# A change to a kernel

A Trainium2 kernel in Tile. Each change is traced through the code before it is run; then its result is given, and at the end why.

## The inputs

From the reference program:

~~~python
kernel_name = 'mk_gnn_resnorm_d1_gnn_r8_3df9fb'
_drawn_inputs = setup_inputs
def setup_inputs(seed: int=0):
    np.random.seed(seed)
    _w = jnp.asarray
    def _rec_inputs():
        import jax
        import jax.numpy as jnp
        _gk = jax.random.key(seed)
        x = -0.0006008 + 1.001 * jax.random.normal(jax.random.fold_in(_gk, 1), (6250, 128), jnp.float32)
        src = jax.random.randint(jax.random.fold_in(_gk, 2), (100000,), 0, 6250, jnp.int32)
        dst = jax.random.randint(jax.random.fold_in(_gk, 3), (100000,), 0, 6250, jnp.int32)
        _o = jnp.argsort(dst, stable=True)
        src = src[_o]
        dst = dst[_o]
        edge_attr_128 = 0.000167468 + 1.0002 * jax.random.normal(jax.random.fold_in(_gk, 11), (100000, 128), jnp.float32)
        return (x, src, dst, edge_attr_128)
    x, src, dst, edge_attr_128 = _rec_inputs()
    def _L0_gnn_setup():
        import jax, jax.numpy as jnp
        import numpy as np
        N_NODES = 2500
        N_EDGES = 40000
        D = 128
        LN_EPS = 1e-05
        key = jax.random.key(seed)
        k1, k2, k3, k4 = jax.random.split(key, 4)
        x = jax.random.normal(k1, (N_NODES, D), dtype=jnp.float32)
        edge_index = jax.random.randint(k2, (2, N_EDGES), 0, N_NODES, dtype=jnp.int64)
        edge_attr = jax.random.normal(k3, (N_EDGES, D), dtype=jnp.float32)
        W = jax.random.normal(k4, (3 * D, D), dtype=jnp.float32) / np.sqrt(3 * D)
        b = jnp.zeros((D,), dtype=jnp.float32)
        gamma = jnp.ones((D,), dtype=jnp.float32)
        beta = jnp.zeros((D,), dtype=jnp.float32)
        return {'x': x, 'edge_index': edge_index, 'edge_attr': edge_attr, 'W': W, 'b': b, 'gamma': gamma, 'beta': beta}
    _L0_gnn_all = _L0_gnn_setup()
    _L0_gnn_in = {k: v for k, v in _L0_gnn_all.items() if k in ('W', 'b', 'gamma', 'beta')}
    del _L0_gnn_all
    return {'x': x, 'src': src, 'dst': dst, 'edge_attr_128': edge_attr_128, 'L0_gnn_W': _L0_gnn_in['W'], 'L0_gnn_b': _L0_gnn_in['b'], 'L0_gnn_gamma': _L0_gnn_in['gamma'], 'L0_gnn_beta': _L0_gnn_in['beta']}
def setup_inputs(seed=0):
    import zlib
    import numpy as np
    out = dict(_drawn_inputs(seed))
    spreads = {'L0_gnn_b': (0.0, 0.1), 'L0_gnn_gamma': (1.0, 0.2), 'L0_gnn_beta': (0.0, 0.1)}
    factors = {}
    for name, (base, spread) in spreads.items():
        noise = np.random.default_rng([zlib.crc32(name.encode()), seed]).standard_normal(out[name].shape)
        drawn = base * np.exp(spread * noise) if base else spread * noise
        out[name] = jnp.asarray(drawn.astype(out[name].dtype))
    for name, factor in factors.items():
        out[name] = (out[name] * factor).astype(out[name].dtype)
    return out
~~~

## The kernel

This version passes the check below. Parts that the changes do not touch are left out, as marked.

~~~python
from contextlib import ExitStack
import concourse.bass as bass
import concourse.tile as tile
from concourse import mybir
from concourse._compat import with_exitstack
from concourse.masks import make_identity
F32 = mybir.dt.float32
BF16 = mybir.dt.bfloat16
F16 = mybir.dt.float16
I32 = mybir.dt.int32
AF = mybir.ActivationFunctionType
ALU = mybir.AluOpType
AX = mybir.AxisListType
P = 128
D = 128
LN_EPS = 1e-5
N = 6250
E = 100000
TILES = 782
LAST = E - (TILES - 1) * P
NB, BN = 50, 125
RUN = 8
NPAD = 6400
PT = 4
WN = 42
TABLES = [(0, 512), (0, 1536), (0, NPAD)]
PIECES = 196
TABLE_FROM = [0, 13, 45, PIECES]
HALF = PIECES // 2
BANKS = {"hp": 2, "sel": 3, "tr": 1}
SPLITS = [(168, 4, 320, [8, 12, 24, 44, 44, 36]),
          (124, 3, 192, [42, 42, 40]),
          (124, 3, 192, [42, 42, 40]),
          (124, 3, 192, [42, 42, 40]),
          (80, 2, 128, [40, 40]),
          (80, 2, 128, [40, 40]),
# ... lines 37 to 44 stand in the diff
PG_AT = 192
XG = 4
ROW = 132
ACW = 130
MAGIC = 12582912.0
BIG = 1.0e4
TINY = 1.0e-12
def first_tiles():
    out = [0]
    for n, _, _, _ in SPLITS:
        out.append(out[-1] + n)
    assert out[-1] == TILES
    return out
def dram_ap(t, offset, ap):
    return bass.AP(tensor=t.tensor, offset=t.offset + offset, ap=ap)
def col_bc(t, n):
    return t.unsqueeze(2).to_broadcast([t.shape[0], t.shape[1], n])
def row_bc(t, n):
    return t.unsqueeze(1).to_broadcast([t.shape[0], n, t.shape[1]])
def flat(t):
    return t.rearrange("p t d -> p (t d)")
def fast_path(ctx, tc, io, bad_d, found):
    nc = tc.nc
    first_tile = first_tiles()
    const = ctx.enter_context(tc.tile_pool(name="const", bufs=1))
    dram = ctx.enter_context(tc.tile_pool(name="dram", bufs=1, space=bass.MemoryType.DRAM))
    psum = ctx.enter_context(tc.tile_pool(name="psum", bufs=1, space=bass.MemoryType.PSUM))
# ... lines 72 to 78 left out
    sorted_d = [dram.tile([NB * k * P + n * P, ROW], F32, name=f"sorted{s}")
                for s, (n, k, _, _) in enumerate(SPLITS)]
    tabs = ctx.enter_context(tc.tile_pool(name="tabs", bufs=1))
    place_pool = ctx.enter_context(tc.tile_pool(name="place", bufs=1))
    edge = ctx.enter_context(tc.tile_pool(name="edge", bufs=2))
    early = ExitStack()
    setup = early.enter_context(tc.tile_pool(name="setup", bufs=1))
    proj_pool = early.enter_context(tc.tile_pool(name="proj", bufs=2))
# ... lines 87 to 101 left out
    dst0_i = setup.tile([1, BY_PE, PT * P], I32, name="dst0_i")
    DG = 2
    held = {}
    def edge_feats(q):
        t0 = q * PT
        g = min(DG, PIECES - q)
        eT = edge.tile([P, DG * PT * P], F32, name="eT", bufs=3)
        for n in ([(0, g)] if q else [(i, 1) for i in range(g)]):
            c0, c1 = n[0] * PT * P, min((n[0] + n[1]) * PT * P, (TILES - t0) * P)
            nc.sync.dma_start(eT[:, c0:c1], io["eT"][:, t0 * P + c0:t0 * P + c1])
# ... lines 112 to 126 left out
    nc.scalar.dma_start(dst0_i, dram_ap(io["dstC"], 0, [[BY_PE * PT * P, 1], [PT * P, BY_PE],
# ... lines 128 to 147 left out
    spare_i = setup.tile([P, TMAX], I32, name="spare_i")
    nc.gpsimd.iota(spare_i, pattern=[[P, TMAX]], base=0, channel_multiplier=1)
# ... lines 150 to 156 left out
    before = const.tile([P, P], BF16, name="before")
# ... lines 158 to 162 left out
    spare = const.tile([P, TMAX], F32, name="spare")
    part_w = const.tile([P, 1], F32, name="part_w")
    over_w = const.tile([P, 2], F32, name="over_w")
    def constants():
# ... lines 167 to 170 left out
        nc.vector.tensor_scalar(before, iota_row, part, None, op0=ALU.is_gt)
        nc.vector.tensor_scalar(minus_h, ident, -1.0, None, op0=ALU.mult)
    def more_constants():
        nc.vector.tensor_copy(ident_h, ident)
        nc.vector.tensor_copy(ident_f16, ident)
        nc.vector.tensor_scalar(over_w[:, 0:1], part, WN - 0.5, float(WN), op0=ALU.is_gt,
                                op1=ALU.mult)
        nc.vector.tensor_scalar(over_w[:, 1:2], part, 2 * WN - 0.5, float(WN), op0=ALU.is_gt,
                                op1=ALU.mult)
        nc.vector.tensor_tensor(part_w, part, over_w[:, 0:1], op=ALU.subtract)
        nc.vector.tensor_tensor(part_w, part_w, over_w[:, 1:2], op=ALU.subtract)
    def late_constants():
        nc.vector.tensor_scalar(minus_f16, ident, -1.0, None, op0=ALU.mult)
        nc.vector.tensor_scalar(twice_f16, ident, 2.0, None, op0=ALU.mult)
# ... lines 185 to 188 left out
    def clean():
        nc.scalar.copy(flat(empty), none[:, 0:1].to_broadcast([P, RUN * ROW]))
        nc.scalar.copy(empty[:, :, D], none[:, 1:2].to_broadcast([P, RUN]))
    def clear(s, p0, n, queue):
        _, k, f, _ = SPLITS[s]
# ... lines 194 to 204 left out
    def signs():
        with tc.manual_schedule(engines={mybir.EngineType.Pool}):
            nc.gpsimd.tensor_scalar(gamma_r, gamma_r, 0.0, 2.0, op0=ALU.is_ge, op1=ALU.mult)
# ... lines 208 to 210 left out
        nc.scalar.copy(sgn, spread)
    def weights(j0, j1):
        nc.vector.tensor_reduce(wsum[:, j0:j1], w3[:, j0:j1, :], axis=AX.X, op=ALU.add)
        nc.vector.tensor_scalar(wmean[:, j0:j1], wsum[:, j0:j1], 1.0 / D, None, op0=ALU.mult)
        for j in range(j0, j1):
            nc.vector.scalar_tensor_tensor(w[:, j, :], w3[:, j, :], wmean[:, j:j + 1], sgn,
                                           op0=ALU.subtract, op1=ALU.mult)
# ... lines 218 to 220 left out
    def weights_pool(j):
        nc.gpsimd.tensor_scalar(wmean[:, j:j + 1], wsum[:, j:j + 1], 1.0 / D, None, op0=ALU.mult)
        nc.gpsimd.tensor_tensor(w[:, j, :], w3[:, j, :], wmean[:, j:j + 1].to_broadcast([P, D]),
                                op=ALU.subtract)
        nc.gpsimd.tensor_tensor(w[:, j, :], w[:, j, :], sgn, op=ALU.mult)
    xb0 = setup.tile([P, 3, D], BF16, name="xb0")
    def first_rows():
        ps = psum.tile([P, XG, P], F32, name="tr", bufs=BANKS["tr"])[:, 0, :]
        nc.tensor.matmul(ps, x0, w[:, 1, :], start=True, stop=True, skip_group_check=True)
        yield
        for i in range(3):
            nc.scalar.copy(xb0[:, i, :], ps)
            if i < 2:
                yield
                nc.tensor.matmul(ps, minus_h, xb0[:, i, :], start=False, stop=True,
                                 skip_group_check=True)
        yield
    def biases():
        nc.vector.tensor_reduce(wsum[:, 3:4], b_bc.unsqueeze(1), axis=AX.X, op=ALU.add)
        nc.vector.tensor_scalar(wmean[:, 3:4], wsum[:, 3:4], 1.0 / D, None, op0=ALU.mult)
        nc.vector.scalar_tensor_tensor(bias, b_bc, wmean[:, 3:4], sgn, op0=ALU.subtract,
                                       op1=ALU.mult)
# ... lines 243 to 246 left out
    def source_blocks(t0, t1, part=None):
        c = slice(t0, t1)
        if part != 1:
            source_rows(c)
        if part != 0:
            source_places(t0, t1, c)
    def source_rows(c):
        nc.vector.tensor_copy(src_f[:, c], src_i[:, c])
        nc.vector.tensor_scalar(sloc[:, c], src_f[:, c], 0.5, 1.0 / NB, op0=ALU.add, op1=ALU.mult)
        nc.vector.tensor_scalar(sloc[:, c], sloc[:, c], -0.5, MAGIC, op0=ALU.add, op1=ALU.add)
        nc.vector.tensor_scalar(sloc[:, c], sloc[:, c], -MAGIC, None, op0=ALU.add)
        nc.vector.scalar_tensor_tensor(bkt[:, c], sloc[:, c], -float(NB), src_f[:, c],
                                       op0=ALU.mult, op1=ALU.add)
        nc.vector.tensor_copy(bkt_h[:, c], bkt[:, c])
    def source_places(t0, t1, c):
        nc.vector.tensor_scalar(src_f[:, c], bkt[:, c], 0.5, -0.25, op0=ALU.mult, op1=ALU.add)
        nc.vector.tensor_scalar(src_f[:, c], src_f[:, c], MAGIC, None, op0=ALU.add)
        nc.vector.tensor_scalar(src_f[:, c], src_f[:, c], -MAGIC, None, op0=ALU.add)
        for s, (_, k, _, _) in enumerate(SPLITS):
            u0, u1 = max(t0, first_tile[s]), min(t1, first_tile[s + 1])
            if u0 < u1:
                nc.vector.scalar_tensor_tensor(bkt[:, u0:u1], src_f[:, u0:u1],
                                               2.0 * k * P - 2.0, bkt[:, u0:u1],
                                               op0=ALU.mult, op1=ALU.add)
# ... lines 271 to 273 left out
    bad = const.tile([P, 8], F32, name="bad")
    nc.vector.memset(bad, 0.0)
    ones_f = const.tile([P, 1], F32, name="ones_f")
    nc.vector.memset(ones_f, 1.0)
    drel = setup.tile([HALF, 2, PT * P], BF16, name="drel")
    minus0 = setup.tile([HALF, 2], F32, name="minus0")
    drel0 = setup.tile([1, BY_PE, PT * P], BF16, name="drel0")
    minus00 = setup.tile([1, BY_PE], F32, name="minus00")
    def first_windows(h0, h1):
        for h in range(h0, h1):
            if h < DIRECT:
                nc.scalar.copy(drel0[:, h, :], dst0_i[:, h, :])
                continue
            if h == DIRECT:
                nc.scalar.mul(minus00, dst0_i[:, :, 0], -1.0)
            nc.scalar.activation(drel0[:, h, :], dst0_i[:, h, :], AF.Identity,
                                 bias=minus00[:, h:h + 1])
    def windows():
        nc.scalar.mul(minus0, dst_i[:, :, 0], -1.0)
        for h in range(2):
            nc.scalar.activation(drel[:, h, :], dst_i[:, h, :], AF.Identity,
                                 bias=minus0[:, h:h + 1])
        nc.scalar.dma_start(drel_d.rearrange("(p h) e -> p (h e)", h=2), flat(drel))
    def check_windows():
# ... lines 298 to 305 stand in the diff
        nc.vector.tensor_scalar(ends[:, :, 0], ends[:, :, 0], 0.0, None, op0=ALU.is_lt)
        nc.vector.tensor_scalar(ends[:, :, 1], ends[:, :, 1], WN - 0.5, None, op0=ALU.is_gt)
        for h in range(2):
            nc.vector.tensor_tensor(bad[:HALF, h:h + 1], ends[:, h, 0:1], ends[:, h, 1:2],
                                    op=ALU.add)
    base_f = setup.tile([1, PIECES], F32, name="base_f")
    base_t = setup.tile([1, PIECES], F32, name="base_t")
    base_c = const.tile([1, PIECES], I32, name="base_c")
    pieces_of = list(zip(TABLE_FROM, TABLE_FROM[1:]))
    def bases(k):
        if 0 in k:
            nc.vector.tensor_copy(base_f, base_i)
        for i in k:
            (q0, q1), (lo, hi) = pieces_of[i], TABLES[i]
            nc.vector.tensor_scalar(base_t[:, q0:q1], base_f[:, q0:q1], float(lo), float(hi - WN),
                                    op0=ALU.max, op1=ALU.min)
            nc.vector.tensor_scalar(base_c[:, q0:q1], base_t[:, q0:q1], -float(lo), None,
                                    op0=ALU.add)
    def check_bases():
        nc.vector.tensor_tensor(base_t, base_t, base_f, op=ALU.not_equal)
        nc.vector.tensor_reduce(bad[0:1, 3:4], base_t.unsqueeze(1), axis=AX.X, op=ALU.add)
    xa = tabs.tile([P, NB, 3 * D], BF16, name="xa")
# ... lines 328 to 333 left out
    def project(g, k):
        nonlocal n_banks
        t0 = g * XG
        m = XG if k == 1 else min(XG, NB - t0)
# ... lines 338 to 340 left out
        ps = psum.tile([P, XG, P], F32, name=name, bufs=BANKS[name])
        for j in range(m):
            nc.tensor.matmul(ps[:, j, :], xT[:, j * P:(j + 1) * P], w[:, min(k, 1), :],
                             start=j == 0, stop=j == m - 1, skip_group_check=True)
        yield
        full = ps[:, :m, :]
        if k == 0:
            o = [xa[:, t0:t0 + m, i * D:(i + 1) * D] for i in range(3)]
            nc.vector.tensor_tensor(full, full, row_bc(bias, m), op=ALU.add)
            yield
# ... lines 351 to 353 left out
        for i in range(2):
            nc.scalar.copy(o[i], full)
            if g == 0 and k == 1:
                store_part(xb_t, i)
            yield
            nc.tensor.matmul(full, minus_h, o[i], start=False, stop=True, skip_group_check=True)
            yield
        if g == 0 and k == 1:
            nc.scalar.copy(o[2], full)
            store_part(xb_t, 2)
            yield
# ... lines 365 to 369 left out
        yield
# ... lines 371 to 377 left out
        if k == 2:
            nc.sync.dma_start(
                dram_ap(xb_d[2], t0 * D, [[NB * D, P], [NPAD * D, 3], [1, m * D]]),
                xb_t[:, :, :m, :].rearrange("p i t d -> p i (t d)"))
        yield
    room = [const.tile([P, NB], F32, name=f"room{s}") for s in range(len(SPLITS))]
    place_i = const.tile([P, TILES], I32, name="place_i")
    for r in room:
        nc.vector.memset(r, -1.0)
    def places(s, t0, T):
        cap = SPLITS[s][1] * P
        oh = place_pool.tile([P, NB, TMAX], BF16, name="oh")
        sc = place_pool.tile([P, NB, TMAX], F16, name="sc")
        far = place_pool.tile([P, NB, TMAX], F16, name="far")
        oh_v, sc_v, far_v = [
            bass.AP(tensor=t.tensor, offset=t.offset, ap=[list(t.ap[0]), [T, NB], [1, T]])
            for t in (oh, sc, far)]
        early = t0 < sum(SPLITS[0][3][:3])
        parts = [(0, NB)] if early else [(0, NB // 2), (NB // 2, NB)]
        for b0, b1 in parts:
            nc.vector.tensor_tensor(oh_v[:, b0:b1, :], row_bc(bkt_h[:, t0:t0 + T], b1 - b0),
                                    col_bc(iota_p[:, b0:b1], T), op=ALU.is_equal)
            yield
        for b0, b1 in parts:
            nc.vector.tensor_tensor_scan(flat(sc_v[:, b0:b1, :]), flat(oh_v[:, b0:b1, :]),
                                         zero_p.to_broadcast([P, (b1 - b0) * T]),
                                         sc_v[:, b0 - 1, T - 1:T] if b0 else 0.0,
                                         op0=ALU.add, op1=ALU.max)
            yield
        end = place_pool.tile([P, NB + 1], F32, name="end")
        nc.vector.memset(end[:, 0:1], 0.0)
        nc.vector.tensor_copy(end[:, 1:], sc_v[:, :, T - 1])
        cnt = place_pool.tile([P, NB], BF16, name="cnt")
        nc.vector.tensor_tensor(cnt, end[:, 1:], end[:, :NB], op=ALU.subtract)
        yield
        ps = counts
        nc.tensor.matmul(ps[:, 0:NB], before, cnt, start=True, stop=True)
# ... lines 415 to 422 stand in the diff
            if not early:
                nc.scalar.activation(flat(sc_v[:, b0:b1, :]), flat(sc_v[:, b0:b1, :]), AF.Square)
            yield
        if early:
            nc.vector.tensor_tensor(sc_v, sc_v, oh_v, op=ALU.mult)
        pos_t = place_pool.tile([P, TMAX], F32, name="pos")
        pos = pos_t[:, :T]
        if t0 == 0:
            nc.vector.tensor_tensor(far_v, far_v, sc_v, op=ALU.add)
            nc.vector.tensor_reduce(pos, far_v.rearrange("p b t -> p t b"), axis=AX.X, op=ALU.add)
            yield
        else:
            yield
            sums = counts
            if early:
                terms = [(ident_f16, sc_v, 0), (ident_f16, far_v, 0)]
            else:
                terms = [(ident_f16, sc_v, 0), (minus_f16, sc_v, 1), (twice_f16, far_v, 0)]
            for k, (wt, v, back) in enumerate(terms):
                for b in range(0, NB, PG):
                    c0, c1 = b * T, min(b + PG, NB) * T
                    skip = back if b == 0 else 0
                    row = bass.AP(tensor=v.tensor, offset=v.offset + c0 + skip - back,
                                  ap=[list(v.ap[0]), [1, c1 - c0 - skip]])
                    nc.tensor.matmul(sums[:, skip:c1 - c0], wt, row,
                                     start=(k == 0 and b == 0),
                                     stop=(k == len(terms) - 1 and b + PG >= NB),
                                     skip_group_check=True)
            yield
# ... lines 452 to 472 stand in the diff
        nc.vector.tensor_scalar(n, room[0], SPLITS[0][2] - 0.5, None, op0=ALU.is_gt)
        nc.vector.tensor_reduce(bad[:, 4:5], n.unsqueeze(1), axis=AX.X, op=ALU.max)
    def check_room(s):
        for s, r in [(s, room[s])]:
            _, k, f, _ = SPLITS[s]
            n = place_pool.tile([P, NB], F32, name="n_edges")
            nc.vector.tensor_scalar(n, r, 1.0, None, op0=ALU.add)
            lo = place_pool.tile([P, NB], F32, name="lo")
            nc.vector.tensor_scalar(lo, n, float(f), None, op0=ALU.is_lt)
            nc.vector.scalar_tensor_tensor(lo, n, float(k * P), lo, op0=ALU.is_gt, op1=ALU.add)
            red = place_pool.tile([P, 1], F32, name="red")
            nc.vector.tensor_reduce(red, lo.unsqueeze(1), axis=AX.X, op=ALU.max)
            nc.vector.tensor_tensor(bad[:, 2:3], bad[:, 2:3], red, op=ALU.add)
    def flags():
        found.append(nc.values_load(
            bad_d[0:1, 0:1], min_val=0, max_val=1 << 20,
            skip_runtime_bounds_check_because="a sum of small counts"))
    def all_checks():
        nc.tensor.matmul(counts[0:1, 0:8], ones_f, bad, start=True, stop=True)
        bad_n = const.tile([1, 1], F32, name="bad_n")
        nc.vector.tensor_reduce(bad_n, counts[0:1, 0:8].unsqueeze(1), axis=AX.X, op=ALU.add)
        nc.vector.tensor_copy(bad_d, bad_n)
    HS, HG = 9, 3
    hs_of = [const.tile([P, HG * PT, ROW], F32, name=f"hs{i}") for i in range(HS // HG)]
# ... lines 497 to 499 left out
    def fill(q, n):
        r, t0 = q % HS, q * PT
        m = min(n * PT, TILES - t0)
        j = r % HG * PT
        nc.scalar.copy(hs_of[r // HG][:, j:j + m, D], sloc[:, t0:t0 + m])
    def edge_loads(q):
        if q % DG or q >= PIECES:
            return
        t0 = q * PT
        g = min(DG, PIECES - q)
        if ("eT", q // DG) not in held:
            edge_feats(q)
        db = edge.tile([P, DG * PT * P], BF16, name="db", bufs=3)
        if q >= BY_PE:
            c1 = g * PT * P
            nc.sync.dma_start(
                db[:, :c1], dram_ap(drel_d, t0 * P, [[0, P], [1, c1]]))
        held[q // DG] = (held.pop(("eT", q // DG)), db)
    def edge_window(q):
        if q >= PIECES or q < DIRECT:
            return
        k = sum(q >= x for x in TABLE_FROM[1:])
        base = nc.values_load(base_c[0:1, q:q + 1], engines=[mybir.EngineType.SP],
                              min_val=0, max_val=TABLES[k][1] - TABLES[k][0] - WN,
                              skip_runtime_bounds_check_because="kept inside the table")
        win = edge.tile([P, D], BF16, name="win", bufs=6)
        i = nc.sync.dma_start(win[:3 * WN, :], xb_d[k][:, bass.ds(base, WN), :])
        held["win", q] = win
        return i
    def hot_row(q):
        db = psum.tile([P, PT * P], F32, name="sel", bufs=BANKS["sel"])
        nc.tensor.matmul(db, ones_h[0:1, :], drel0[0:1, q, :], start=True, stop=True)
        held["row", q] = db
    def edge_hot(q):
        if q >= PIECES:
            return
        m = min(PT, TILES - q * PT)
        c0 = q % DG * PT * P
        db = held[q // DG][1][:, c0:c0 + m * P]
        if q < BY_PE:
            if ("row", q) not in held:
                hot_row(q)
            db = held.pop(("row", q))
        oh = edge.tile([P, PT * P], BF16, name="ohd", bufs=3)
        nc.vector.tensor_scalar(oh[:, :m * P], db, part if q < DIRECT else part_w, None,
# ... lines 545 to 550 stand in the diff
        eT = held[q // DG][0][:, c0:c0 + m * P]
        oh, win = held.pop(("oh", q)), held.pop(("win", q), None)
        hp = psum.tile([P, PT, P], F32, name="hp", bufs=2)
        for j in range(m):
# ... lines 555 to 560 stand in the diff
                for i in range(3):
                    pe(nc.tensor.matmul(hp[:, j, :], oh[:, at], xb0[:, i, :], start=False,
                                        stop=j == m - 1 and i == 2, skip_group_check=True))
                continue
# ... lines 565 to 577 stand in the diff
    def scatters(n, tied):
        total, seen, at = sum(c for _, c in done), 0, []
        for i, c in done:
            seen += c
            while len(at) < n and seen * n >= (len(at) + 1) * total:
                at.append(i)
        done.clear()
        for k, (s, q, j) in enumerate(waiting[:n]):
            t = q * PT + j
            parts = P if t < TILES - 1 else LAST
            i = nc.gpsimd.indirect_dma_start(
                out=sorted_d[s][:, :],
                out_offset=bass.IndirectOffsetOnAxis(ap=place_i[:parts, t:t + 1], axis=0),
                in_=hs_all[q % HS][:parts, j, :], in_offset=None,
            )
            if tied:
                tc.add_manual_dep(i.ins, at[k].name, written, reason="rows behind products")
            tc.declare_no_dep(i.ins, group=f"scatter{s}", reason="rows of different edges")
            tc.add_to_no_dep_group(f"scatter{s}", i.ins)
            if q < EARLY:
                tc.declare_no_dep(i.ins, group="clear", reason="see check_early")
                tc.add_to_no_dep_group("early", i.ins)
        del waiting[:n]
    late = {}
    def open_late():
        early.close()
# ... lines 604 to 610 left out
        for _ in range(BANKS["sel"]):
            sel = psum.tile([P, PT, P], F32, name="sel", bufs=BANKS["sel"])
            nc.tensor.matmul(flat(sel), ones_h, row_bc(ones_h, PT), start=True, stop=True)
    KMAX = 2 * max(k for _, k, _, _ in SPLITS)
# ... lines 615 to 619 left out
    def cuts():
        t = beta2
        nc.vector.tensor_tensor(g2, gamma_bc, sgn, op=ALU.mult)
        nc.vector.tensor_scalar(t, g2, 1.0e-30, None, op0=ALU.max)
        nc.vector.reciprocal(rg, t)
        nc.vector.tensor_tensor(t, rg, beta_bc, op=ALU.mult)
        nc.vector.tensor_scalar(t, t, -1.0, BIG, op0=ALU.mult, op1=ALU.min)
# ... lines 627 to 629 left out
        nc.vector.tensor_reduce(bad[:, 5:6], t.unsqueeze(1), axis=AX.X, op=ALU.max)
# ... lines 631 to 636 left out
    def acc_scale(i0, i1):
# ... lines 638 to 641 left out
        for i in range(i0, i1):
            b0, m = i * AB, min(AB, NB - i * AB)
            nc.vector.tensor_tensor(acc[:, b0:b0 + m, 0:D], acc[:, b0:b0 + m, 0:D],
                                    row_bc(late["rg"], m), op=ALU.mult)
# ... lines 646 to 654 left out
    class Pairs:
        def __init__(self, turn, s, p, n):
# ... lines 657 to 660 left out
            self.groups = [(j0, min(m, self.k - j0)) for j0 in range(0, self.k, m)]
# ... lines 662 to 671 left out
        def turn(self):
            self.ohn = late["blk"].tile([P, KMAX, P], BF16, name="ohn", bufs=2)
            half = self.ohe.bitcast(BF16)
            for j0, m in [(0, self.k)]:
                tr = psum.tile([P, PT, P], F32, name="tr", bufs=BANKS["tr"]).bitcast(BF16)
                tr = tr.rearrange("p t (h d) -> p (t h) d", h=2)
                for j in range(m):
                    pe(nc.tensor.transpose(tr[:, j, :], half[:, j0 + j, 1::2], ident_h))
                self.tr = tr
        def turned(self):
            nc.scalar.copy(self.ohn[:, :self.k, :], self.tr[:, :self.k, :])
        def seed(self, g):
            j0, m = self.groups[g]
            self.sel[g] = psum.tile([P, PT, P], F32, name="sel", bufs=BANKS["sel"])
            nc.scalar.copy(self.sel[g][:, :m, :], self.hl[:, j0:j0 + m, 0:D])
        def pick(self, g):
            j0, m = self.groups[g]
            if g in self.sel:
                sel = self.sel[g]
            else:
                name = "hp" if (g + self.p * len(self.groups)) % 2 else "sel"
                sel = psum.tile([P, PT, P], F32, name=name, bufs=BANKS[name])
                nc.tensor.matmul(sel[:, :m, :], ident, self.hl[:, j0:j0 + m, 0:D], start=True,
                                 stop=False, skip_group_check=True)
                self.sel[g] = sel
            for j in range(m):
                b = self.block(j0 + j)
                for i in range(3):
                    pe(nc.tensor.matmul(sel[:, j, :], self.ohn[:, j0 + j, :],
                                        xa[:, b, i * D:(i + 1) * D], start=False,
                                        stop=j == m - 1 and i == 2, skip_group_check=True))
        def square(self, g):
            blk, m = late["blk"], self.groups[g][1]
# ... lines 705 to 712 left out
        def root(self, g):
            m = self.groups[g][1]
            self.rstd[g] = late["blk"].tile([P, PT], F32, name="rstd", bufs=4)
            nc.vector.reciprocal(self.rstd[g][:, :m], self.std[g][:, :m])
        def scale(self, g):
            j0, m = self.groups[g]
            rstd = self.rstd[g]
            for j in range(m):
                nc.vector.scalar_tensor_tensor(self.msg[:, j0 + j, 0:D], self.sel[g][:, j, :],
                                               rstd[:, j:j + 1], cut, op0=ALU.mult, op1=ALU.max)
# ... lines 723 to 731 left out
        def add(self, i=0):
# ... lines 733 to 738 left out
    class Unit:
# ... lines 740 to 744 left out
        def load(self):
            self.hl = late["blk"].tile([P, KMAX, ROW], F32, name="hl", bufs=4)
            for i in range(self.n):
                j0 = i * self.kp
                nc.sync.dma_start(flat(self.hl[:, j0:j0 + self.kp, :]),
# ... lines 750 to 764 left out
        def turned(self):
            nc.scalar.copy(self.ohn[:, :self.k, :], self.tr[:, :self.k, :])
        def seed(self, g, engine):
            j0, m = g * self.kp, self.kp
            name = "hp" if (self.p0 + g) % 4 == 3 else "sel"
            sel = psum.tile([P, PT, P], F32, name=name, bufs=BANKS[name])
            if engine is nc.scalar:
                nc.scalar.copy(sel[:, :m, :], self.hl[:, j0:j0 + m, 0:D])
            else:
                nc.tensor.matmul(sel[:, :m, :], ident, self.hl[:, j0:j0 + m, 0:D], start=True,
                                 stop=False, skip_group_check=True)
            self.sel[g] = sel
        def pick(self, g, engine=None):
            j0, m = g * self.kp, self.kp
            self.seed(g, engine)
            sel = self.sel[g]
            for j in range(m):
                b = 2 * (self.p0 + g) + j % 2
                for i in range(3):
                    nc.tensor.matmul(sel[:, j, :], self.ohn[:, j0 + j, :],
# ... lines 785 to 803 left out
        def scale(self, g):
            for j in range(self.kp):
                jj = g * self.kp + j
                nc.vector.scalar_tensor_tensor(self.msg[:, jj, 0:D], self.sel[g][:, j, :],
                                               self.rstd[:, jj:jj + 1], cut, op0=ALU.mult,
                                               op1=ALU.max)
        def sums(self, g):
            if (self.p0 + g) % 2:
                pa_t = psum.tile([P, PT, P], F32, name="hp", bufs=BANKS["hp"])
# ... lines 813 to 826 left out
        def begin(self, engine):
# ... lines 828 to 830 left out
            engine.tensor_tensor(self.y, acc[:, b0:b0 + m, 0:D], row_bc(g2, m), op=ALU.mult)
        def stats(self):
            self.total = late["fin"].tile([P, FN], F32, name="total", bufs=4)
            for j in range(self.m):
                nc.vector.scalar_tensor_tensor(self.y[:, j, :], beta_p,
                                               acc[:, self.b0 + j, D:D + 1], self.y[:, j, :],
                                               op0=ALU.mult, op1=ALU.add,
# ... lines 838 to 848 left out
        def norm(self):
# ... lines 850 to 853 left out
            nc.vector.scalar_tensor_tensor(self.shift[:, :m], self.total[:, :m], -1.0 / D,
                                           self.frstd[:, :m], op0=ALU.mult, op1=ALU.mult)
        def end(self, last=None):
# ... lines 857 to 862 left out
            elif last is None:
                nc.gpsimd.tensor_tensor(y, y, col_bc(self.frstd[:, :m], D), op=ALU.mult)
                nc.gpsimd.tensor_tensor(y, y, col_bc(self.shift[:, :m], D), op=ALU.add)
            else:
                for j in range(m):
                    nc.vector.tensor_scalar(y[:, j, :], y[:, j, :], self.frstd[:, j:j + 1],
                                            self.shift[:, j:j + 1], op0=ALU.mult, op1=ALU.add)
            nc.sync.dma_start(io["out"][:, self.b0 * D:(self.b0 + m) * D], flat(y))
    n_split = len(SPLITS)
    def run(g, n=1):
        for _ in range(n):
            next(g, None)
    n_step = 8
    pieces = []
    for s in range(n_split):
        t = first_tile[s]
        for T in SPLITS[s][3]:
            pieces.append((t / PT, places(s, t, T), T, s))
            t += T
        assert t == first_tile[s + 1]
    order = ExitStack()
    order.enter_context(tc.manual_schedule(engines={
        mybir.EngineType.PE, mybir.EngineType.DVE, mybir.EngineType.Activation,
        mybir.EngineType.SP}))
    def warm_up(n):
        for _ in range(n):
            ps = psum.tile([P, PT, P], F32, name="hp", bufs=2)
            nc.tensor.matmul(flat(ps), ones_h, row_bc(ones_h, PT), start=True, stop=True)
    warm_up(6)
    constants()
    weight_sums(1)
    first_windows(0, 1)
    signs()
    weight_sums(2)
    with tc.manual_schedule(engines={mybir.EngineType.Pool}):
        weights_pool(1)
        weights_pool(2)
    warm_up(2)
    hot_row(0)
    source_blocks(0, n0)
# ... lines 903 to 940 stand in the diff
    n_todo = len(todo)
    others = {1: lambda: (bases(range(1, len(TABLES))), late_loads(), clean()),
              8: lambda: source_blocks(8 * n0, 316), 16: lambda: source_blocks(316, 472),
              24: lambda: source_blocks(472, 628), 32: lambda: source_blocks(628, TILES),
              2: late_constants, 4: lambda: weights(0, 1), 5: biases,
              0: lambda: source_blocks(n0, 8 * n0), 10: check_early, 36: check_windows,
              37: check_bases, 38: cuts, 44: lambda: open_late()}
    x_at = {24 + i: i for i in range(n_xs)}
    s_at = {40: (0, 4), 41: (4, 7), 42: (7, 10), 43: (10, n_xs)}
    steps_at = {}
    free = 10
    for n, (want, g, T, s) in enumerate(pieces):
        if n == 0:
            continue
        if n == 1:
            at_slots = [0] * 5
        elif n == 2:
            at_slots = [1, 1, 2, 3, 3, 3, 4, 4]
        elif n == 3:
            at_slots = [4, 5, 5, 6, 6, 7, 8, 8, 8, 9, 9]
        else:
            at_slots = [int(free + i * T / 42) for i in (0, 1, 2, 3, 4, 5, 5, 6, 7, 8, 9)]
            free += T / 42 * 10
# ... lines 964 to 981 left out
    def second(step):
        return lambda x: step(x) if len(x.groups) > 1 else None
    def single(step):
        return lambda x: step(x) if len(x.groups) == 1 else None
    def lone(step):
        return second(lambda x: step(x) if x.n == 1 else None)
    def twin(step):
        return second(lambda x: step(x) if x.n > 1 else None)
    FLOW = [(15, twin(lambda x: x.add(1))), (14, twin(lambda x: x.add(0))),
            (14, lone(lambda x: x.add())), (11, second(lambda x: (x.root(1), x.scale(1)))),
# ... lines 992 to 994 left out
            (8, second(lambda x: x.pick(1))), (6, second(lambda x: x.pick(0))),
            (5, single(lambda x: x.pick(0))),
            (7, second(lambda x: x.seed(1))), (5, second(lambda x: x.seed(0))),
            (3, single(lambda x: (x.turned(), x.seed(0)))),
            (9, second(lambda x: x.square(1))), (7, lambda x: x.square(0)),
            (4, second(lambda x: x.turned())), (2, lambda x: x.turn()),
# ... lines 1001 to 1003 left out
    def work(n):
        nonlocal n_steps
        for _ in range(n):
# ... lines 1007 to 1011 left out
                    load_pairs(*pairs[i // 4])
                    continue
                if off == 0:
                    at_work[i // 4] = Pairs(i // 4, *pairs[i // 4])
                step(at_work[i // 4])
            n_steps += 1
    LEAD, ENDQ, ENDS = 6, 1, 0
    LAG = 5
    due = [(first_tile[s] // PT + LAG, 4 * first_item[s - 1]) for s in range(1, n_split)]
    q, at0 = due[-1]
    due.append((q + (TILES // PT + ENDQ - q) * 2 * TWINS // (NB // 2), at0 + 4 * TWINS))
    due.append((-(-TILES // PT) + ENDQ, len(pairs) * 4 + ENDS))
    def steps_due(q):
        for (q0, n0), (q1, n1) in zip(due, due[1:]):
            if q0 <= q < q1:
                return n0 + (n1 - n0) * (q - q0) // (q1 - q0)
        return 0
    cleared = {s: 0 for s in range(n_split)}
    def clear_pairs(s, n):
        for p0 in range(cleared[s], min(cleared[s] + n, NB // 2)):
            i = clear(s, p0, 1, nc.sync)
            if s == 0:
# ... lines 1034 to 1040 stand in the diff
        for i in range(slots):
            q = p0 + i
            for g in groups:
                run(g)
            while ahead <= min(q + 4, 3 + q + q // 3):
                edge_loads(ahead)
                edge_window(ahead)
# ... lines 1048 to 1054 stand in the diff
                run(g)
            n = steps_due(q + 1) - n_steps
            work(min(n, 1))
            if q >= DIRECT:
                evict(s, q)
            if not TIE[0] <= q < TIE[1]:
                scatters(len(waiting), False)
            for g in steps_at.pop(q, []):
                run(g)
            work(n - 1)
            if TIE[0] < q < TIE[1]:
                scatters(len(waiting) - PT, True)
            if s == 0:
                if todo and q >= DIRECT and q % 4 != 3:
                    groups = groups[-5:] + [project(*todo.pop(0))]
                    run(groups[-1])
                    if n_todo - len(todo) in loads:
                        load_x(*loads.pop(n_todo - len(todo)))
                clear_pairs(0, 2 if i > 1 else 0)
            if q in x_at:
                acc_load(x_at[q])
            if q in others:
# ... lines 1077 to 1189 left out
G_NODES = 8
def general_path(ctx, tc, io):
# ... lines 1192 to 1195 left out
    const = ctx.enter_context(tc.tile_pool(name="g_const", bufs=1))
    dram = ctx.enter_context(tc.tile_pool(name="g_dram", bufs=1, space=bass.MemoryType.DRAM))
    psum = ctx.enter_context(tc.tile_pool(name="g_psum", bufs=2, space=bass.MemoryType.PSUM))
# ... lines 1199 to 1201 left out
    groups = [(b0, min(G_NODES, NB - b0)) for b0 in range(0, NB, G_NODES)]
# ... lines 1203 to 1221 left out
    before = const.tile([P, P], F32, name="g_before")
    nc.vector.tensor_scalar(before, kmm, 0.0, None, op0=ALU.is_ge)
# ... lines 1224 to 1227 left out
    with tc.tile_pool(name="g_node", bufs=2) as node:
# ... lines 1229 to 1232 left out
        for b0, n in groups:
            xa = node.tile([P, G_NODES, D], F32, name="g_xa")
            xb = node.tile([P, G_NODES, D], F32, name="g_xb")
            for j in range(n):
# ... lines 1237 to 1239 left out
                nc.scalar.copy(xT[:, :BN], pt[:, 0, :BN])
# ... lines 1241 to 1243 left out
                nc.scalar.copy(xb[:BN, j, :], ph[:BN, 1, :])
# ... lines 1245 to 1255 left out
    with tc.tile_pool(name="g_load", bufs=2) as load, tc.tile_pool(name="g_work", bufs=2) as work:
        for e0, parts, n in chunks:
# ... lines 1258 to 1272 left out
            for j0 in range(0, n, G_GROUP):
                m = min(G_GROUP, n - j0)
                ga = work.tile([P, G_GROUP, D], F32, name="g_ga")
                gb = work.tile([P, G_GROUP, D], F32, name="g_gb")
                for t, tab, ix in ((ga, xa_d, si), (gb, xb_d, di)):
                    for j in range(m):
                        nc.gpsimd.indirect_dma_start(
                            out=t[:parts, j, :], out_offset=None, in_=tab[:, :],
                            in_offset=bass.IndirectOffsetOnAxis(
                                ap=ix[:parts, j0 + j:j0 + j + 1], axis=0),
# ... lines 1283 to 1285 left out
                for j in range(m):
                    nc.vector.scalar_tensor_tensor(
                        same[:parts, j, :parts], srow_t[:, j0 + j, :],
                        sf[:parts, j0 + j:j0 + j + 1], before[:parts, :parts],
                        op0=ALU.is_equal, op1=ALU.mult, accum_out=count[:parts, j:j + 1],
                    )
                first = work.tile([P, G_GROUP], F32, name="g_first")
                nc.vector.scalar_tensor_tensor(
                    first[:parts, :m], count[:parts, :m], 1.5, soff[:parts, j0:j0 + m],
                    op0=ALU.is_le, op1=ALU.mult,
# ... lines 1296 to 1300 left out
                for j in range(m):
                    nc.tensor.transpose(pt[:, j, :parts], et[:parts, j0 + j, :],
                                        ident[:parts, :parts])
                eT = work.tile([P, G_GROUP, P], F32, name="g_eT")
                nc.scalar.copy(eT[:, :m, :parts], pt[:, :m, :parts])
# ... lines 1306 to 1323 left out
                for j in range(m):
                    nc.vector.scalar_tensor_tensor(
                        z[:parts, j, :], ph[:parts, j, :], mv[:parts, j, 0:1], gamma_bc[:parts],
                        op0=ALU.subtract, op1=ALU.mult,
                    )
                    nc.vector.scalar_tensor_tensor(
                        z[:parts, j, :], z[:parts, j, :], rstd[:parts, j:j + 1], beta_bc[:parts],
                        op0=ALU.mult, op1=ALU.add,
# ... lines 1332 to 1339 left out
                nc.scalar.copy(sums[:parts, :m, :], pm[:parts, :m, :])
# ... lines 1341 to 1346 left out
    with tc.tile_pool(name="g_fin", bufs=2) as fin:
        for b0, n in groups:
# ... lines 1349 to 1366 left out
            for j in range(n):
                nc.vector.tensor_scalar(y[:BN, j, :], a0[:, j, :], mv[:BN, j, 0:1],
                                        rstd[:BN, j:j + 1], op0=ALU.subtract, op1=ALU.mult)
            nc.sync.dma_start(io["out"][:BN, b0 * D:(b0 + n) * D], flat(y[:BN, :n, :]))
def kernel(**inputs):
# ... lines 1372 to 1386 left out
    srcT = np.pad(src, (0, pad)).reshape(TILES, P).T
    eT = np.pad(ea, ((0, pad), (0, 0))).T
    dstC = np.pad(dst, (0, PIECES * PT * P - E), mode="edge").reshape(PIECES, PT * P)
    arrays = {
        "x": x, "src": src, "dst": dst, "ea": ea, "W": a["L0_gnn_W"], "b": a["L0_gnn_b"],
        "gamma": a["L0_gnn_gamma"], "beta": a["L0_gnn_beta"], "xT": xT, "xN": xN,
        "x0": x[:P].T, "xblk": xblk, "srcT": srcT, "eT": eT, "dstC": dstC.reshape(HALF, 2, PT * P),
# ... lines 1394 to 1404 left out
~~~

## The check

Each version is built for the chip and then run in the instruction-level simulator with its race detector on. The run must end, and the outputs must be finite and agree with the reference within bounds. A version can fail by a data race, a semaphore race, a deadlock, NaN or inf, wrong values, a read of memory that it has not written, or a refusal by the build. The simulator fills memory that was never written with NaN and refuses most reads of bytes that still belong to an earlier tile. Tile gives a tile its slot at its first write; tiles of one tag take their slots in the order in which the code first writes them, while other ready work may be reordered; a deadlock over slots is found when the kernel is built.

## Change 1, to the kernel above

~~~diff
--- before.py
+++ after.py
@@ -37,8 +37,8 @@
           (82, 2, 128, [42, 40])]
 EARLY = 19
 TMAX = 44
-BY_PE = 4
-DIRECT = 2
+BY_PE = 6
+DIRECT = 3
 FIRST = 20
 FN = 4
 PG = 7
@@ -298,8 +298,10 @@
         ends = setup.tile([HALF, 2, 2], F32, name="ends")
         nc.vector.tensor_reduce(ends[:, :, 0], dst_i, axis=AX.X, op=ALU.min)
         nc.vector.tensor_reduce(ends[:, :, 1], dst_i, axis=AX.X, op=ALU.max)
-        nc.vector.tensor_scalar(bad[0:1, 6:6 + DIRECT], ends[0:1, 0:DIRECT, 1], P - 0.5, None,
-                                op0=ALU.is_gt)
+        for h in range(2):
+            n = (DIRECT + 1 - h) // 2
+            nc.vector.tensor_scalar(bad[0:n, 6 + h:7 + h], ends[0:n, h:h + 1, 1], P - 0.5, None,
+                                    op0=ALU.is_gt)
         for h in range(2):
             nc.vector.tensor_scalar(ends[:, h, :], ends[:, h, :], minus0[:, h:h + 1], None,
                                     op0=ALU.add)
@@ -415,8 +417,9 @@
         nc.tensor.matmul(ps[:, NB:2 * NB], ones_h, cnt, start=True, stop=True)
         yield
         nc.vector.tensor_tensor(at, room[s], ps[:, 0:NB], op=ALU.add)
-        nc.vector.tensor_tensor(room[s], room[s], ps[:, NB:2 * NB], op=ALU.add)
         nc.vector.tensor_tensor(at, at, end[:, :NB], op=ALU.subtract)
+        if t0:
+            nc.vector.tensor_tensor(room[s], room[s], ps[:, NB:2 * NB], op=ALU.add)
         for b0, b1 in parts:
             nc.vector.tensor_tensor(far_v[:, b0:b1, :], oh_v[:, b0:b1, :],
                                     col_bc(at[:, b0:b1], T), op=ALU.mult)
@@ -452,21 +455,22 @@
             nc.vector.tensor_reduce(pos, sums[:, :PG * T].rearrange("p (g t) -> p t g", g=PG),
                                     axis=AX.X, op=ALU.add)
         place = place_pool.tile([P, TMAX], F32, name="place")
-        over = place_pool.tile([P, TMAX], F32, name="over")
         if early:
             nc.vector.scalar_tensor_tensor(place[:, :T], pos, 2.0, bkt[:, t0:t0 + T],
                                            op0=ALU.mult, op1=ALU.add)
-            nc.vector.tensor_scalar(over[:, :T], pos, cap - 0.5, None, op0=ALU.is_gt)
         else:
             nc.vector.scalar_tensor_tensor(place[:, :T], pos, 1.0, bkt[:, t0:t0 + T],
                                            op0=ALU.add, op1=ALU.add)
-            nc.vector.tensor_scalar(over[:, :T], pos, 2.0 * cap - 2.0, None, op0=ALU.is_gt)
+        top = cap - 0.5 if early else 2.0 * cap - 2.0
         other = place_pool.tile([P, TMAX], F32, name="other")
         nc.vector.scalar_tensor_tensor(other[:, :T], spare[:, :T],
                                        float(NB * cap + (t0 - first_tile[s]) * P),
                                        place[:, :T], op0=ALU.add, op1=ALU.subtract)
-        nc.vector.tensor_tensor(other[:, :T], other[:, :T], over[:, :T], op=ALU.mult)
+        nc.vector.scalar_tensor_tensor(other[:, :T], pos, top, other[:, :T], op0=ALU.is_gt,
+                                       op1=ALU.mult)
         nc.vector.tensor_tensor(place_i[:, t0:t0 + T], place[:, :T], other[:, :T], op=ALU.add)
+        if t0 == 0:
+            nc.vector.tensor_tensor(room[s], room[s], ps[:, NB:2 * NB], op=ALU.add)
         yield
     def check_early():
         n = place_pool.tile([P, NB], F32, name="n_edges")
@@ -545,6 +549,9 @@
                                 op0=ALU.is_equal)
         held["oh", q] = oh
     def edges(s, q):
+        for _ in edge_parts(q):
+            pass
+    def edge_parts(q):
         t0 = q * PT
         m = min(PT, TILES - t0)
         c0 = q % DG * PT * P
@@ -555,6 +562,8 @@
             at = slice(j * P, (j + 1) * P)
             pe(nc.tensor.matmul(hp[:, j, :], eT[:, at], w[:, 2, :], start=j == 0, stop=False,
                                 skip_group_check=True), 4)
+            if q == 0:
+                yield
         for j in range(m):
             at = slice(j * P, (j + 1) * P)
             if q < DIRECT:
@@ -565,13 +574,15 @@
             pe(nc.tensor.matmul(hp[:, j, :], oh[:3 * WN, at], win[:3 * WN, :],
                                 start=False, stop=j == m - 1, skip_group_check=True))
         held["hp", q] = hp
+        yield
     def evict(s, q):
         t0 = q * PT
         m = min(PT, TILES - t0)
         hs, hp = hs_all[q % HS], held.pop(("hp", q))
         if q % HG == 0:
             fill(q, HG)
-        nc.scalar.copy(hs[:, :m, 0:D], hp[:, :m, :])
+        for j0, j1 in [(0, 2), (2, m)] if q == 0 else [(0, m)]:
+            nc.scalar.copy(hs[:, j0:j1, 0:D], hp[:, j0:j1, :])
         waiting.extend((s, q, j) for j in range(m))
     TIE = (12, 195)
     waiting = []
@@ -903,38 +914,51 @@
     first, second = pieces[0][1], pieces[1][1]
     run(first, 3)
     rows0 = first_rows()
-    run(rows0)
     run(first)
-    run(rows0, 3)
     edge_loads(0)
     edge_hot(0)
+    parts0 = edge_parts(0)
+    run(rows0, 3)
+    run(parts0, 2)
+    run(rows0)
+    run(parts0, 2)
+    run(parts0)
     nc.vector.tensor_copy(spare, spare_i)
     run(first, 3)
-    more_constants()
-    edges(0, 0)
-    first_windows(1, DIRECT + 1)
+    first_windows(1, 2)
     hot_row(1)
     evict(0, 0)
     scatters(PT, False)
+    edge_hot(1)
+    more_constants()
+    edges(0, 1)
+    first_windows(2, DIRECT)
+    evict(0, 1)
+    scatters(PT, False)
     groups = [project(0, 1)]
     run(groups[0])
-    edge_hot(1)
-    bases([0])
     run(second, 2)
-    edges(0, 1)
-    run(groups[0])
-    evict(0, 1)
-    scatters(PT, False)
+    hot_row(2)
     run(groups[0], 2)
     run(second)
-    hot_row(DIRECT)
+    run(second)
     run(groups[0], 2)
     edge_loads(2)
+    edge_hot(2)
+    edges(0, 2)
+    bases([0])
     run(groups[0])
-    edge_window(2)
+    evict(0, 2)
+    scatters(PT, False)
+    run(second, 4)
+    edge_window(DIRECT)
+    edge_window(DIRECT + 1)
+    first_windows(DIRECT, DIRECT + 1)
+    edge_hot(DIRECT)
     load_x(0, 0)
+    edge_loads(4)
+    windows()
     first_windows(DIRECT + 1, BY_PE)
-    windows()
     todo = [(g, 1) for g in range(1, n_proj[1])]
     todo += [(g, k) for g in range(n_proj[0]) for k in (2, 0)]
     loads = {2 * g + n_proj[1] - 4: (g, 0) for g in range(1, n_proj[0])}
@@ -1034,7 +1058,7 @@
                 tc.declare_no_dep(i.ins, group="early", reason="see check_early")
                 tc.add_to_no_dep_group("clear", i.ins)
             cleared[s] = p0 + 1
-    ahead = 3
+    ahead = DIRECT + 2
     for s, (n_tiles, _, _, _) in enumerate(SPLITS):
         p0, p1 = first_tile[s] // PT, -(-first_tile[s + 1] // PT)
         slots = p1 - p0
@@ -1048,7 +1072,8 @@
                 ahead += 1
             if s + 1 < n_split and i >= slots - (30 if s else 26):
                 clear_pairs(s + 1, 1 if slots > NB // 2 else 2)
-            edge_hot(q + 2)
+            if q + 2 > DIRECT:
+                edge_hot(q + 2)
             if q >= DIRECT:
                 edges(s, q)
             for g in groups:
~~~

### Trace

1. The hunks in order.
   - `BY_PE` 4→6 and `DIRECT` 2→3 resize `dst0_i`, `drel0` and `minus00`, and piece 2 becomes a direct piece.
   - `check_windows` writes `bad` columns 6 and 7 per half.
   - `places` moves the `room[s]` update, and for `t0 == 0` puts it last.
   - `over` is removed; one `scalar_tensor_tensor` compares `pos` with `top`.
   - `edges` becomes a generator, `edge_parts`, which yields after each of the first products of piece 0 (tag "hp").
   - `evict` splits its copy for piece 0.
   - The prologue is reordered: pieces 0, 1 and 2 are computed, evicted and scattered there, and the runs of `second` and `groups[0]` move.
   - `ahead` starts at 5, and `edge_hot(q + 2)` is guarded.

2. Sizes. `dst0_i` becomes 6·512·4 = 12288 bytes (was 8192), `drel0` 6144 (was 4096), and `minus00` 24. That adds about 6 KiB per partition to `setup`; `over` gives back 176 bytes. Other tiles of the pools are left out, so no total can be formed.

3. `check_windows`. Piece q sits at partition q // 2, half q % 2. For h=0, n = (3+1)//2 = 2 covers pieces 0 and 2; for h=1, n = 1 covers piece 1. The output `bad[0:n, 6+h:7+h]` and input `ends[0:n, h:h+1, 1]` are both [n, 1] and start at partition 0. Columns 6 and 7 exist in the [P, 8] tile, which `nc.vector.memset(bad, 0.0)` fills. It runs before `ends` is shifted by `minus0`, as it must.

4. Does moving the `room` update change values? `at` = `room[s]` + counts − `end` is formed before the update either way. For `t0 == 0` the update reads `ps` = `counts` in the generator's last step. The next writer of `counts` is the fourth step of `second`, which the prologue runs after all seven of `first` (3+1+3). The totals are still in the bank, and the values match.

5. New `other`: `(pos is_gt top) mult other`, with `top` an immediate and `pos` in SBUF. For an early piece the old threshold was `cap - 0.5`, for a late one `2.0 * cap - 2.0`; `top` keeps both. In-place on `other` has equal patterns, so each element is read before its own write.

6. Piece 0 in parts. `first_rows` takes four runs: product; copy 0; product and copy 1; product and copy 2. The prologue runs 3, then `run(parts0, 2)`, then 1, then 2 more parts, and the final `run(parts0)` reads `xb0[:, 0..2]`, all written by then. Could interleaving break accumulation? "hp" and "tr" are different PSUM tiles, and two live tiles take separate banks. The Trainium skill's PSUM page says a first matmul clears written bits over its own 2 KiB bank only, so the `start=True` for j=0 does not touch the other group. The fifth run sets `held["hp", 0]` before `evict(0, 0)` pops it.

7. Row masks. `first_windows` runs for h=0, 1, 2, then 3 (where `minus00` is computed), then 4 and 5. `hot_row(1)` and `hot_row(2)` follow their windows; `edge_hot(3)` follows window 3. In the loop q=2 calls `edge_hot(4)`; nothing is repeated or missed. For q=4, `edge_loads(4)` has filled `held[2]`, and `db` comes from the row product because 4 < 6. `windows()` writes `drel_d` before `edge_loads(6)` reads it.

8. Table for `edge_window(3)`. `groups[0]` has had 1+2+2+1 = 6 runs before it. Counting `project(0, 1)`: products; copy and store 0; product; copy and store 1; product; copy and store 2. The third `store_part` falls in run 6, so all three parts are issued before the window load. `store_part` itself is left out. `bases([0])` comes before too. In the loop `ahead` = 5 first advances at q=2 (limit min(6, 5) = 5), so window 5 follows 3 and 4.

9. Projections now begin at q=4 (q=3 is barred by `q % 4 != 3`): 4, 5, 6, 8, … 41 gives 29 slots. `n_proj` is left out; with 13 groups for the 50 blocks and 3 for table 1, 28 are needed, which fits, the last at q=40 and before `open_late` at 44.

10. Scatter indices: who writes `place_i` for tiles 8 to 11 before `scatters` for piece 2? `SPLITS[0][3]` starts `[8, 12, ...]`, so `first` covers tiles 0–7 and `second` tiles 8–19. Piece 2 has `t = q * PT + j` = 8, 9, 10, 11, so `second` must have reached `nc.vector.tensor_tensor(place_i[:, t0:t0 + T], ...)`.

11. Counting steps of `second` (t0=8, `early` true, one part): 1 `oh_v`; 2 scan; 3 `cnt`; 4 the `counts` matmuls; 5 `at` and `far_v`; 6 `sc_v` product, then the bare `yield` of the `else`; 7 the `sums` matmuls; 8 `place`, `other` and `place_i`. The same count for `first` gives 7, matching 3+1+3 before its scatters.

12. The prologue runs `run(second, 2)`, `run(second)`, `run(second)`: four. Then come `edges(0, 2)`, `evict(0, 2)`, `scatters(PT, False)`, and only after that `run(second, 4)`. Is the waiting list perhaps still holding earlier rows? `evict(0, 0)` and `evict(0, 1)` each add four and are each followed by `scatters(PT, False)`, which deletes four. So this third call takes exactly piece 2 and emits `place_i[:parts, 8:9]` to `11:12` as offsets.

13. Is `place_i` initialised elsewhere? It is a `const` tile with only `for r in room` memset beside it; the other printed writer is step 8 of `places`. Dependencies follow the written order, so the scatter has no producer for columns 8–11, and the later write becomes a write after its read. In the old code piece 2 was evicted in the loop at q=2, after the five runs of `second` at slot 0. That order is gone. Reordering by the scheduler cannot put the write ahead of a read traced first.

14. Remaining places: `more_constants` still precedes `part_w` in `edge_hot(3)` and `ident_f16` in step 7 of `second`. `eT` has three buffers for groups 0, 1 and 2, and the fourth comes at q=3. Both hold.

15. Weighing: the piece 2 scatters read index columns that nothing has written, on every schedule. The simulator's fill would serve as row numbers, so a read of unwritten memory, or an offset out of bounds from it, is expected first. Space in `setup` is the only rival, and it cannot be summed. Forecast: the version fails by reading never-written `place_i`.

Verdict before the run: it reads memory that it has not written, or goes out of bounds (chance of passing: 4 in 100).

### Result

The version read memory that it had not written, or went out of bounds.

~~~text
RuntimeError: Attempt to read data for sbuf tensor place_i_190 (id: 71) accessed memory that's uninitialized
~~~

## Trying a fix

Steps 12 and 13 found this fault: `place_i_190` in the message is the `place_i` whose columns 8 to 11 the piece 2 scatters read before step 8 of `second`. The repair must trace that write first; moving only the scatter call keeps the new prologue.

~~~diff
--- before.py
+++ after.py
@@ -950,6 +950,6 @@
     run(groups[0])
     evict(0, 2)
+    run(second, 4)
     scatters(PT, False)
-    run(second, 4)
     edge_window(DIRECT)
     edge_window(DIRECT + 1)
~~~

Four earlier runs of `second` plus `run(second, 4)` make eight, so `place_i` columns 8 to 19 are written before the scatters read 8 to 11. The five runs still listed for slot 0 find a finished generator and do nothing. No tile or byte is added, and the build already passed. A second fault behind the first remains possible, mainly in the left-out lines or in the values after the reordered prologue. Chance of passing: 86 in 100.

The patched version passed the check.

The pass confirms that the scatters now follow the step that writes their columns. The patch cures the fault and adds no more order than the offsets need; it gives up only the place of these scatters ahead of `run(second, 4)`. Moving that run above `evict(0, 2)` would serve too. "find a finished generator" is inexact: the generator waits at its last `yield`, and the first further run ends it. The fill of `steps_at` is left out. The patched version was not run on a chip.

## Why change 1 failed

An indirect scatter reads its index columns like any other operand, so the step that writes them has to be traced before it. Tile takes dependencies from the order traced; a write traced later merely follows the read. The rule comes from the message and the code's order.

Before the change the scatters of piece 2 came in the loop at q=2, after the slot-0 steps of `second` (`DIRECT = 2`).

A chip would be harmed too: unwritten bytes would serve as destination rows.

The trace in hindsight. The forecast was right, and steps 10 to 13 decided it. Step 4 is wrong in one detail: the old code subtracted `end` from `at` after the `room[s]` update. Only `at = room[s] + counts` came before it in both, which is enough for its conclusion, since the subtraction does not read `room[s]`. Recounted, the 7 steps of `first`, the 8 of `second`, the 6 runs of `groups[0]`, the 29 projection slots and the 6 KiB of growth hold. Left-out lines or a guess carry part of step 8 (the gap in `project` and `store_part`), step 9 (`n_proj`), the slot-0 runs in step 13 and part of step 14 (the rest of `edge_feats`). The pass of the patched version settles the space doubt of step 2 for the build, and the other reordered accesses as far as the simulator goes. No second fault showed.

To carry over. When a change moves a read, such as an indirect scatter's read of its index columns, ahead of generator steps, count the steps already run and check that the one writing what it reads has been traced before it.
